# A change to a kernel

A Trainium2 kernel in raw Bass. Each change is traced through the code before it is run; then its result is given, and at the end why.

## The inputs

The reference program's inputs, by name, type and shape:

~~~text
x: float32 [3125, 128]
src: int32 [53125]
dst: int32 [53125]
L0_gnn_Mw: float32 [3, 128, 256]
L0_gnn_Mb: float32 [3, 128]
L0_gnn_Uw: float32 [3, 128, 1664]
L0_gnn_Ub: float32 [3, 128]
L0_gnn_bn_g: float32 [3, 128]
L0_gnn_bn_b: float32 [3, 128]
L0_gnn_mix_w: float32 [3, 128, 128]
L0_gnn_mix_b: float32 [3, 128]
L0_gnn_ln_g: float32 [3, 128]
L0_gnn_ln_b: float32 [3, 128]
~~~

## The kernel

This version passes the check below. Parts that the changes do not touch are left out, as marked.

~~~python
import math
import concourse.bass as bass
from concourse import mybir
from contextlib import ExitStack
FP32 = mybir.dt.float32
BF16 = mybir.dt.bfloat16
I32 = mybir.dt.int32
ALU = mybir.AluOpType
ACT = mybir.ActivationFunctionType
AX = mybir.AxisListType
P = 128
class Signal:
    def __init__(self, sem, per_layer, before=0):
        self.sem, self.per_layer, self.before = sem, per_layer, before
    def at(self, layer, k):
        return layer * self.per_layer + (self.before + k)
class Chain:
    def __init__(self, eng, sem):
        self.eng, self.sem, self.n = eng, sem, 0
    def step(self, ins):
        ins.then_inc(self.sem, 1)
        self.n += 1
    def wait(self):
        self.eng.wait_ge(self.sem, self.n)
    def restart(self):
        if self.n:
            self.wait()
            self.eng.sem_clear(self.sem)
            self.n = 0
# ... lines 30 to 41 left out
def build(nc, x, src, dst, w_pqu, b_qu, w_u, w_mix, v_cols, out):
    N, D = x.shape
    L = w_mix.shape[0]
    E = src.shape[0]
    T = -(-N // P)
    NP = T * P
    LAST = N - (T - 1) * P
    EP, EC = 125, E // 125
    HC = 25
    HCH = EC // HC
    PLAN = slot_plan(N, E, T)
    KW = PLAN[0]
    STRIDE = 8
    WL = KW + STRIDE
    NW = -(-(E // STRIDE + 1) // 16) * 16
    SP_LEN = STRIDE * (NW - 1) + WL
    BINS = 64
    BB = BINS // 4
    GW = 4
    GROUPS = []
# ... lines 62 to 67 left out
    NG = len(GROUPS)
    R = 8
    SQ = 4
# ... lines 71 to 75 left out
    CH = [(c, min(4, T - c)) for c in range(0, T, 4)]
    NC = len(CH)
    INV_N = 1.0 / N
    BN_EPS, LN_EPS, STD_EPS, SLOPE, DELTA = 1e-5, 1e-5, 1e-30, 0.01, 4.0
    ctx = ExitStack()
    with ctx:
        def sb(name, shape, dt=FP32):
            return ctx.enter_context(nc.sbuf_tensor(name, shape, dt))
        def sem(name):
            return ctx.enter_context(nc.semaphore(name))
        src_pad = nc.dram_tensor("src_pad", [SP_LEN], I32).ap()
        windows = nc.dram_tensor("windows", [NW, WL], I32).ap()
        info_dram = nc.dram_tensor("info_by_rank", [NP, 4], I32).ap()
        p_table = nc.dram_tensor("p_table", [NP, D], FP32).ap()
        ident = sb("ident", [P, P])
        ones_d = sb("ones_d", [P, P])
        ones_f = sb("ones_f", [P, P])
        before_f = sb("before_f", [P, P])
        ones_b = sb("ones_b", [P, P], BF16)
        before_b = sb("before_b", [P, P], BF16)
        slot_no = sb("slot_no", [P, T, KW])
# ... lines 97 to 99 left out
        eps_ln = sb("eps_ln", [P, 1])
# ... lines 101 to 125 left out
        hT = sb("hT", [P, NP])
        uT = sb("uT", [P, NP])
        pqu = sb("pqu", [P, T, 3, D])
        w_pqu_sb = sb("w_pqu_sb", [P, 3 * D])
        b_qu_sb = sb("b_qu_sb", [P, 2 * D])
        w_u_sb = sb("w_u_sb", [P, 4, 3 * D])
        w_mix_sb = sb("w_mix_sb", [P, D])
        v_sb = sb("v_sb", [P, 5])
        base = sb("base", [P, 3, T * D])
        flat = base[:, :, :].rearrange("p a f -> p (a f)")
        base_min, base_s1, base_s2 = (base[:, i, :].rearrange("p (t d) -> p t d", d=D) for i in range(3))
        carved = [0]
        def carve(n):
            at = carved[0]
            carved[0] += n
            assert carved[0] <= 3 * T * D
            return flat[:, at:at + n]
# ... lines 143 to 157 left out
        G = sb("G", [P, R, GW * D])
# ... lines 159 to 167 left out
        u_sb = sb("u_sb", [P, 2, D])
        bstats = sb("bstats", [P, T, 6])
        mv = sb("mv", [P, 8])
        cb = sb("cb", [P, 2, 2, 4 * D])
        fstats = sb("fstats", [P, 4, 6])
        fmv = sb("fmv", [P, 2, 4, 2])
        fsd = sb("fsd", [P, 2, 4])
        y_sb = sb("y_sb", [P, 2, 4 * D])
        o_sb = sb("o_sb", [P, 2, 4 * D])
        ps = ctx.enter_context(nc.psum_tensor("ps", [P, 8, 512], FP32))
# ... lines 178 to 221 left out
        u_ready = Signal(sem("update_ready"), T)
        u_turned = Signal(sem("update_turned"), T)
        u_copied = Signal(sem("update_copied"), T)
        bn_var = Signal(sem("bn_variance"), 1)
        bn_sd = Signal(sem("bn_deviation"), 1)
        bn_ready = Signal(sem("bn_ready"), 1)
        uhat = Signal(sem("normalised"), NC)
        mixed = Signal(sem("mixed"), NC)
        biased = Signal(sem("mix_biased"), NC)
        resid = Signal(sem("residual_added"), NC)
        mean_ps = Signal(sem("ln_means"), NC)
        centred = Signal(sem("centred"), NC)
        csq = Signal(sem("centred_squared"), NC)
        var_ps = Signal(sem("ln_variances"), NC)
        ln_log = Signal(sem("ln_logs"), NC)
        ln_sd = Signal(sem("ln_inverse_deviations"), NC)
        scaled = Signal(sem("ln_scaled"), NC)
        affine = Signal(sem("ln_affine"), NC)
        negpart = Signal(sem("negative_part"), NC)
        expd = Signal(sem("exponential"), NC)
        h_ready = Signal(sem("h_ready"), NC, before=NC)
        pqu_ps = Signal(sem("pqu_products"), T, before=T)
        p_copied = Signal(sem("p_copied"), T, before=T)
        qu_copied = Signal(sem("qu_copied"), T, before=T)
        p_scattered = Signal(sem("p_scattered"), 16 * T, before=16 * T)
        f_turned = sem("final_turned")
        f_added = sem("final_added")
        f_var = sem("final_variance")
        f_sd = sem("final_deviation")
        f_done = sem("final_done")
        f_out = [sem(f"outputs_scattered{i}") for i in range(2)]
        def rows_out(c):
            return 16 * sum(CH[i][1] for i in range(c % 2, c + 1, 2))
        block = ctx.enter_context(nc.Block())
        def hot(t):
            return slice(t * P, (t + 1) * P)
        def cols(c):
            t0, nt = CH[c]
            return slice(t0 * P, (t0 + nt) * P)
        def over_bins(ap):
            return ap.rearrange("p (q f) -> p q f", q=4)
        @block.sync
        def _(sp):
            sp.dma_start(dst_i[:, :], dst.rearrange("(p c) -> p c", p=EP)).then_inc(s_dst, 16)
            sp.wait_ge(s_const, 1)
            sp.dma_start(src_pad[0:E].rearrange("(p c) -> p c", p=EP),
                         src.rearrange("(p c) -> p c", p=EP)).then_inc(s_srcp, 16)
            sp.dma_start(src_pad[E:SP_LEN].rearrange("(a c) -> a c", a=1), zeros_i[:, :]).then_inc(s_srcp, 16)
            sp.dma_start(w_pqu_sb[:, :], w_pqu[0]).then_inc(s_wc, 16)
            sp.dma_start(b_qu_sb[:, :], b_qu[0:1, :].to_broadcast([P, 2 * D])).then_inc(s_wc, 16)
            sp.wait_ge(s_srcp, 32)
            sp.dma_start(windows, bass.AP(tensor=src_pad.tensor, offset=0,
                                          ap=[[STRIDE, NW], [1, WL]])).then_inc(s_win, 16)
            sp.wait_ge(s_infod, 16 * T)
            sp.dma_start(info_r[:, :, :], info_dram.rearrange("(t p) f -> p t f", p=P)).then_inc(s_infor, 16)
            def weights(l, last):
                if isinstance(l, int) and l == 0:
                    pass
                sp.dma_start(w_u_sb[:, :, :], w_u[bass.ds(l, 1)].rearrange("a p k f -> (a p) k f")
                             if not isinstance(l, int) else w_u[l]).then_inc(s_wa, 16)
                sp.dma_start(w_mix_sb[:, :], w_mix[bass.ds(l, 1)].rearrange("a p f -> (a p) f")
                             if not isinstance(l, int) else w_mix[l]).then_inc(s_wa, 16)
                sp.dma_start(v_sb[:, :], v_cols[bass.ds(l, 1)].rearrange("a p f -> (a p) f")
                             if not isinstance(l, int) else v_cols[l]).then_inc(s_wa, 16)
            weights(0, False)
            with sp.Fori(0, L - 1) as l:
                sp.wait_ge(pqu_ps.sem, pqu_ps.at(l, 0))
                sp.wait_ge(qu_copied.sem, qu_copied.at(l, 0))
                sp.dma_start(w_pqu_sb[:, :], w_pqu[bass.ds(l + 1, 1)].rearrange("a p f -> (a p) f")).then_inc(s_wc, 16)
                sp.dma_start(b_qu_sb[:, :], b_qu[bass.ds(l + 1, 1), :].to_broadcast([P, 2 * D])).then_inc(s_wc, 16)
                sp.wait_ge(affine.sem, affine.at(l, NC))
                weights(l + 1, True)
        @block.gpsimd
        def _(pool):
            g = nc.gpsimd
            g.memset(zeros_i[:, :], 0).then_inc(s_const, 1)
            g.iota(digits[:, :, :], [[1, P], [0, HC]], base=0, channel_multiplier=0,
                   allow_small_or_imprecise_dtypes=True).then_inc(s_const, 1)
            g.memset(ones_b[:, :], 1.0)
            g.memset(ones_f[:, :], 1.0)
            g.memset(ones_d[:, :], 1.0 / D)
            g.memset(ident[:, :], 0.0)
            g.memset(eps_ln[:, :], LN_EPS)
            g.memset(eps_std[:, :], STD_EPS)
            g.memset(two_c[:, :], 2.0)
            for t in range(T):
                g.memset(plan_sb[:, t:t + 1], float(PLAN[t]))
            g.memset(x_r[:, T - 1, :], 0.0)
            g.iota(slot_no[:, :, :], [[0, T], [1, KW]], base=0, channel_multiplier=0,
                   allow_small_or_imprecise_dtypes=True)
            g.iota(node_no[:, :], [[P, T]], base=0, channel_multiplier=1).then_inc(s_const, 1)
            pool.wait_ge(s_const, 3)
            g.affine_select(out=ident[:, :], in_=ident[:, :], compare_op=ALU.not_equal, fill=1.0,
                            base=0, pattern=[[-1, P]], channel_multiplier=1)
            g.affine_select(out=before_f[:, :], in_=ones_f[:, :], compare_op=ALU.is_gt, fill=0.0,
                            base=0, pattern=[[1, P]], channel_multiplier=-1)
            g.affine_select(out=before_b[:, :], in_=ones_b[:, :], compare_op=ALU.is_gt, fill=0.0,
                            base=0, pattern=[[1, P]], channel_multiplier=-1).then_inc(s_const, 1)
            pool.wait_ge(s_info, 1)
            for t in range(T):
                g.indirect_dma_start(info_dram, bass.IndirectOffsetOnAxis(ap=rank_i[:, t:t + 1], axis=0),
                                     info[:, t, :], None, bounds_check=NP - 1,
                                     oob_is_err=False).then_inc(s_infod, 16)
            pool.wait_ge(s_rows, 1)
            for t in range(T):
                g.indirect_dma_start(x_r[:, t, :], None, x,
                                     bass.IndirectOffsetOnAxis(ap=node_i[:, t:t + 1], axis=0),
                                     bounds_check=N - 1, oob_is_err=False).then_inc(s_xr, 16)
            pool.wait_ge(s_win, 16)
            for t in range(T):
# ... lines 332 to 334 left out
            def scatter_p(l):
                for t in range(T):
                    pool.wait_ge(p_copied.sem, p_copied.at(l, t + 1))
                    pool.sem_inc(s_turn, 1)
                    g.indirect_dma_start(p_table, bass.IndirectOffsetOnAxis(ap=node_i[:, t:t + 1], axis=0),
                                         pqu[:, t, 0, :], None, bounds_check=NP - 1,
                                         oob_is_err=False).then_inc(p_scattered.sem, 16)
# ... lines 342 to 389 left out
        def _(pe):
            mm = nc.tensor.matmul
            cnt = ps[:, 0, 0:T]
            def count(b, first, last):
                for c in range(HC):
                    ins = mm(cnt, hot_lo[:, b, :, c], hot_hi[:, b, :, c],
                             start=first and c == 0, stop=last and c == HC - 1)
                return ins
# ... lines 398 to 414 left out
            for q in range(4):
                mm(ps[:, q, 0:BB * T], before_b[:, :], hb[:, q, :], start=True, stop=True)
                ins = mm(ps[:, 4 + q, 0:BB * T], ones_b[:, :], hb[:, q, :], start=True, stop=True)
            ins.then_inc(s_places, 1)
            for c, (t0, nt) in enumerate(CH):
                if c == 0:
                    pe.wait_ge(s_xr, 16 * T)
                if c >= 2:
                    pe.wait_ge(h_ready.sem, c - 1)
                for i in range(nt):
                    ins = nc.tensor.transpose(ps[:, c % 2, i * D:(i + 1) * D], x_r[:, t0 + i, :], ident[:, :])
                ins.then_inc(s_xT, 1)
            def project(l, t):
                if t == 0:
                    pe.wait_ge(s_wc, 32 * (l + 2))
                if t % 4 == 0:
                    pe.wait_ge(h_ready.sem, h_ready.at(l, t // 4 + 1))
                if t >= 2:
                    pe.wait_ge(p_copied.sem, p_copied.at(l, t - 1))
                    pe.wait_ge(qu_copied.sem, qu_copied.at(l, t - 1))
                mm(ps[:, 4 + t % 2, 0:D], hT[:, hot(t)], w_pqu_sb[:, 0:D], start=True, stop=True)
                mm(ps[:, 6 + t % 2, 0:2 * D], hT[:, hot(t)], w_pqu_sb[:, D:3 * D],
                   start=True, stop=True).then_inc(pqu_ps.sem, 1)
            for t in range(T):
                project(-1, t)
            pe.wait_ge(s_idx, 1)
            nc.tensor.transpose(ps[0:T, 4, 0:P], small[:, 3, :], ident[:, :]).then_inc(s_gT, 1)
            pe.wait_ge(s_most, 1)
            nc.tensor.transpose(ps[0:1, 5, 0:T], extra_t[:, :], ident[0:T, 0:T]).then_inc(s_mostT, 1)
            def stage_a(l):
                for s in range(T + 3):
                    if s < T:
                        for n in tile_groups[s]:
                            _, j, _, nk = GROUPS[n]
                            w = nk * D
                            last = n == tile_groups[s][-1]
                            if j == 0 and s >= 2:
                                pe.wait_ge(sums_read.sem, sums_read.at(l, s - 1))
                            pe.wait_ge(gathered[n % R].sem, gathered[n % R].at(l, slot_before[n]))
                            mm(ps[:, s % 2, 0:w], ident[:, :], G[:, n % R, 0:w], start=j == 0, stop=last)
                            pe.wait_ge(squared.sem, squared.at(l, n + 1))
                            mm(ps[:, 2 + s % 2, 0:w], ident[:, :], sq[:, n % SQ, 0:w], start=j == 0,
                               stop=last).then_inc(pe_used.sem, 1)
                    t = s - 1
                    if 0 <= t < T:
                        pe.wait_ge(std_ready.sem, std_ready.at(l, t + 1))
                        if t >= 2:
                            pe.wait_ge(agg_copied.sem, agg_copied.at(l, t - 1))
                        for i in range(4):
                            ins = nc.tensor.transpose(ps[:, 4 + t % 2, i * D:(i + 1) * D],
                                                      agg[:, t % 2, i * D:(i + 1) * D], ident[:, :])
                        ins.then_inc(agg_turned.sem, 1)
                    t = s - 2
                    if 0 <= t < T:
                        if t == 0:
                            pe.wait_ge(s_wa, 48 * (l + 1))
                        pe.wait_ge(agg_copied.sem, agg_copied.at(l, t + 1))
                        if t >= 1:
                            pe.wait_ge(u_ready.sem, u_ready.at(l, t))
                        for i in range(4):
                            ins = mm(ps[:, 6, 0:3 * D], aggT[:, t % 2, i * D:(i + 1) * D], w_u_sb[:, i, :],
                                     start=i == 0, stop=i == 3)
                        ins.then_inc(z_done.sem, 1)
                    t = s - 3
                    if 0 <= t < T:
                        pe.wait_ge(u_ready.sem, u_ready.at(l, t + 1))
                        if t >= 1:
                            pe.wait_ge(u_copied.sem, u_copied.at(l, t))
                        nc.tensor.transpose(ps[:, 7, 0:D], u_sb[:, t % 2, :], ident[:, :])\
                            .then_inc(u_turned.sem, 1)
            def stage_b(l):
                for s in range(NC + 2):
                    c = s
                    if c < NC:
                        w = CH[c][1] * D
                        pe.wait_ge(uhat.sem, uhat.at(l, c + 1))
                        if c >= 2:
                            pe.wait_ge(biased.sem, biased.at(l, c - 1))
                        mm(ps[:, c % 2, 0:w], w_mix_sb[:, :], uT[:, cols(c)], start=True,
                           stop=True).then_inc(mixed.sem, 1)
                    c = s - 1
                    if 0 <= c < NC:
                        w = CH[c][1] * D
                        pe.wait_ge(resid.sem, resid.at(l, c + 1))
                        if c >= 2:
                            pe.wait_ge(centred.sem, centred.at(l, c - 1))
                        mm(ps[:, 2 + c % 2, 0:w], ones_d[:, :], hT[:, cols(c)], start=True,
                           stop=True).then_inc(mean_ps.sem, 1)
                    c = s - 2
                    if 0 <= c < NC:
                        w = CH[c][1] * D
                        pe.wait_ge(csq.sem, csq.at(l, c + 1))
                        if c >= 2:
                            pe.wait_ge(ln_sd.sem, ln_sd.at(l, c - 1))
                        mm(ps[:, 4 + c % 2, 0:w], ones_d[:, :], cb[:, 1, c % 2, 0:w], start=True,
                           stop=True).then_inc(var_ps.sem, 1)
            with pe.Fori(0, L - 1) as l:
                stage_a(l)
                stage_b(l)
                for t in range(T):
                    project(l, t)
            stage_a(L - 1)
            stage_b(L - 1)
            for c, (t0, nt) in enumerate(CH):
                pe.wait_ge(h_ready.sem, h_ready.at(L - 1, c + 1))
                if c >= 2:
                    pe.wait_ge(f_added, c - 1)
                for i in range(nt):
                    ins = nc.tensor.transpose(ps[:, 6 + c % 2, i * D:(i + 1) * D], hT[:, hot(t0 + i)], ident[:, :])
                ins.then_inc(f_turned, 1)
        @block.scalar
        def _(act):
            f = nc.scalar.activation
            for c in range(NC):
                act.wait_ge(s_xT, c + 1)
                f(hT[:, cols(c)], ps[:, c % 2, 0:CH[c][1] * D], ACT.Copy).then_inc(h_ready.sem, 1)
            def project(l, t):
                act.wait_ge(pqu_ps.sem, pqu_ps.at(l, t + 1))
                f(pqu[:, t, 0, :], ps[:, 4 + t % 2, 0:D], ACT.Copy).then_inc(p_copied.sem, 1)
            for t in range(T):
                project(-1, t)
            act.wait_ge(s_rows, 2)
            act.wait_ge(s_const, 3)
            f(amp[:, :], deg_r[:, :], ACT.Ln, bias=two_c[:, 0:1]).then_inc(s_lnd, 1)
            def stage_a(l):
                for s in range(T + 3):
                    if s < T:
                        for n in tile_groups[s]:
                            w = GROUPS[n][3] * D
                            act.wait_ge(gathered[n % R].sem, gathered[n % R].at(l, slot_before[n]))
                            if n >= SQ:
                                act.wait_ge(pe_used.sem, pe_used.at(l, n - SQ + 1))
                            f(sq[:, n % SQ, 0:w], G[:, n % R, 0:w], ACT.Square).then_inc(squared.sem, 1)
                        act.wait_ge(var_ready.sem, var_ready.at(l, s + 1))
                        f(agg[:, s % 2, 2 * D:3 * D], agg[:, s % 2, 3 * D:4 * D], ACT.Sqrt,
                          bias=eps_std[:, 0:1]).then_inc(std_ready.sem, 1)
                    t = s - 1
                    if 0 <= t < T:
                        act.wait_ge(agg_turned.sem, agg_turned.at(l, t + 1))
                        if t >= 2:
                            act.wait_ge(z_done.sem, z_done.at(l, t - 1))
                        f(aggT[:, t % 2, :], ps[:, 4 + t % 2, :], ACT.Copy).then_inc(agg_copied.sem, 1)
                    t = s - 3
                    if 0 <= t < T:
                        act.wait_ge(u_turned.sem, u_turned.at(l, t + 1))
                        f(uT[:, hot(t)], ps[:, 7, 0:D], ACT.Copy).then_inc(u_copied.sem, 1)
                act.wait_ge(bn_var.sem, bn_var.at(l, 1))
                f(mv[:, 3:4], mv[:, 2:3], ACT.Sqrt).then_inc(bn_sd.sem, 1)
            def stage_b(l, next_layer):
                nc.scalar.preload_act_table_set("natural_log_exp_and_others")
                act.wait_ge(bn_ready.sem, bn_ready.at(l, 1))
                for s in range(NC + 2):
                    c = s
                    if c < NC:
                        w = CH[c][1] * D
                        f(uT[:, cols(c)], uT[:, cols(c)], ACT.Identity, scale=mv[:, 4:5],
                          bias=mv[:, 6:7]).then_inc(uhat.sem, 1)
                        act.wait_ge(mixed.sem, mixed.at(l, c + 1))
                        if c >= 2:
                            act.wait_ge(resid.sem, resid.at(l, c - 1))
                        f(cb[:, 0, c % 2, 0:w], ps[:, c % 2, 0:w], ACT.Identity,
                          bias=v_sb[:, 2:3]).then_inc(biased.sem, 1)
                    c = s - 1
                    if 0 <= c < NC:
                        w = CH[c][1] * D
                        act.wait_ge(centred.sem, centred.at(l, c + 1))
                        if c >= 2:
                            act.wait_ge(scaled.sem, scaled.at(l, c - 1))
                        f(cb[:, 1, c % 2, 0:w], hT[:, cols(c)], ACT.Square).then_inc(csq.sem, 1)
                    c = s - 2
                    if 0 <= c < NC:
                        w = CH[c][1] * D
                        act.wait_ge(var_ps.sem, var_ps.at(l, c + 1))
                        f(cb[:, 1, c % 2, 0:w], ps[:, 4 + c % 2, 0:w], ACT.Ln,
                          bias=eps_ln[:, 0:1]).then_inc(ln_log.sem, 1)
                        act.wait_ge(ln_log.sem, ln_log.at(l, c + 1))
                        f(cb[:, 1, c % 2, 0:w], cb[:, 1, c % 2, 0:w], ACT.Exp,
                          scale=-0.5).then_inc(ln_sd.sem, 1)
                for s in range(NC + 2):
                    c = s
                    if c < NC:
                        act.wait_ge(scaled.sem, scaled.at(l, c + 1))
                        f(hT[:, cols(c)], hT[:, cols(c)], ACT.Identity, scale=v_sb[:, 3:4],
                          bias=v_sb[:, 4:5]).then_inc(affine.sem, 1)
                    c = s - 1
                    if 0 <= c < NC:
                        w = CH[c][1] * D
                        act.wait_ge(negpart.sem, negpart.at(l, c + 1))
                        f(cb[:, 0, c % 2, 0:w], cb[:, 0, c % 2, 0:w], ACT.Exp).then_inc(expd.sem, 1)
                    c = s - 2
                    if next_layer and 0 <= c < NC:
                        for t in range(CH[c][0], CH[c][0] + CH[c][1]):
                            project(l, t)
            with act.Fori(0, L - 1) as l:
                stage_a(l)
                stage_b(l, True)
            stage_a(L - 1)
            stage_b(L - 1, False)
            for c, (t0, nt) in enumerate(CH):
                act.wait_ge(f_var, c + 1)
                f(fsd[:, c % 2, 0:nt], fmv[:, c % 2, 0:nt, 1], ACT.Sqrt, bias=eps_ln[:, 0:1]).then_inc(f_sd, 1)
        @block.vector
        def _(dve):
            v = nc.vector
            ch = Chain(dve, s_dch)
            TT, TS, STT = v.tensor_tensor, v.tensor_scalar, v.scalar_tensor_tensor
# ... lines 621 to 627 left out
            def hots(b, at):
                lo = digit_b[:, 0:1, bass.ds(at, HC)]
                hi = digit_b[:, 1:2, bass.ds(at, HC)]
                TT(hot_lo[:, b, :, :], digits[0:EP, :, :], lo.to_broadcast([EP, P, HC]), ALU.is_equal)
                TT(hot_hi[:, b, :, :], digits[0:EP, 0:T, :], hi.to_broadcast([EP, T, HC]),
                   ALU.is_equal).then_inc(s_digits, 1)
# ... lines 634 to 696 left out
            def project(l, t):
                if t == 0:
                    dve.wait_ge(s_wc, 32 * (l + 2))
                dve.wait_ge(pqu_ps.sem, pqu_ps.at(l, t + 1))
                TT(pqu[:, t, 1:3, :].rearrange("p a d -> p (a d)"), ps[:, 6 + t % 2, 0:2 * D], b_qu_sb[:, :],
                   ALU.add).then_inc(qu_copied.sem, 1)
# ... lines 703 to 709 left out
            def win(b, w, o=0):
                return win_f[:, b, :].rearrange("p (t k) -> p t k", k=WL)[:, :, o:o + w]
            def per_node(ap, w):
                return ap.rearrange("p (t a) -> p t a", a=1).to_broadcast([P, T, w])
# ... lines 714 to 788 left out
            def open_bases():
                own = pqu[:, :, 0, :]
                weight = self_w[:, :].rearrange("p (t a) -> p t a", a=1).to_broadcast([P, T, D])
                ch.step(v.tensor_copy(base_min, own))
                ch.step(TT(base_s1, own, weight, ALU.mult))
                ch.wait()
                ch.step(TT(base_s2, base_s1, own, ALU.mult))
                ch.wait()
# ... lines 797 to 799 left out
                def of_tile(ap, t):
                    return ap[:, bass.ds(t, 1)]
                def row(ap, t):
                    return ap[:, bass.ds(t, 1), :].rearrange("p a d -> p (a d)")
# ... lines 804 to 843 left out
            def finals(l, t):
                A = agg[:, t % 2, :]
# ... lines 846 to 849 left out
                def four(ap):
                    return ap.rearrange("p (k d) -> p d k", k=GW)
# ... lines 852 to 873 left out
            def combine(l, t):
                U = u_sb[:, t % 2, :]
# ... lines 876 to 883 left out
            def stage_a(l):
                dve.wait_ge(p_scattered.sem, p_scattered.at(l, 0))
                open_bases()
                extras(l)
                for s in range(T + 4):
                    if s < T:
                        groups(l, s)
                        finals(l, s)
                    if 0 <= s - 2 < T:
                        combine(l, s - 2)
                    t = s - 4
                    if 0 <= t < T:
                        dve.wait_ge(u_copied.sem, u_copied.at(l, t + 1))
                        n = P if t < T - 1 else LAST
                        ch.step(v.bn_stats(bstats[:, t, :], uT[:, t * P:t * P + n]))
                ch.wait()
                ch.step(v.bn_aggr(mv[:, 0:2], bstats[:, :, :].rearrange("p t s -> p (t s)")))
                ch.wait()
                TS(mv[:, 2:3], mv[:, 1:2], INV_N, BN_EPS, ALU.mult, ALU.add).then_inc(bn_var.sem, 1)
                dve.wait_ge(s_wa, 48 * (l + 1))
                dve.wait_ge(bn_sd.sem, bn_sd.at(l, 1))
                ch.step(v.reciprocal(mv[:, 5:6], mv[:, 3:4]))
                ch.wait()
                ch.step(STT(mv[:, 4:5], mv[:, 5:6], math.sqrt(INV_N), v_sb[:, 0:1], ALU.mult, ALU.mult))
                ch.wait()
                ch.step(TT(mv[:, 7:8], mv[:, 0:1], mv[:, 4:5], ALU.mult))
                ch.wait()
                TT(mv[:, 6:7], v_sb[:, 1:2], mv[:, 7:8], ALU.subtract).then_inc(bn_ready.sem, 1)
            def stage_b(l, next_layer):
                for s in range(NC + 2):
                    c = s
                    if c < NC:
                        w = CH[c][1] * D
                        t_c = cb[:, 0, c % 2, 0:w]
                        dve.wait_ge(biased.sem, biased.at(l, c + 1))
                        ch.step(STT(t_c, t_c, SLOPE, t_c, ALU.mult, ALU.max))
                        ch.wait()
                        TT(hT[:, cols(c)], hT[:, cols(c)], t_c, ALU.add).then_inc(resid.sem, 1)
                    c = s - 1
                    if 0 <= c < NC:
                        w = CH[c][1] * D
                        dve.wait_ge(mean_ps.sem, mean_ps.at(l, c + 1))
                        TT(hT[:, cols(c)], hT[:, cols(c)], ps[:, 2 + c % 2, 0:w], ALU.subtract)\
                            .then_inc(centred.sem, 1)
                    c = s - 2
                    if 0 <= c < NC:
                        w = CH[c][1] * D
                        sd = cb[:, 1, c % 2, 0:w]
                        dve.wait_ge(ln_sd.sem, ln_sd.at(l, c + 1))
                        TT(hT[:, cols(c)], hT[:, cols(c)], sd, ALU.mult).then_inc(scaled.sem, 1)
                for s in range(NC + 2):
                    c = s
                    if c < NC:
                        w = CH[c][1] * D
                        dve.wait_ge(affine.sem, affine.at(l, c + 1))
                        TS(cb[:, 0, c % 2, 0:w], hT[:, cols(c)], 0.0, None, ALU.min).then_inc(negpart.sem, 1)
                    c = s - 1
                    if 0 <= c < NC:
                        w = CH[c][1] * D
                        dve.wait_ge(expd.sem, expd.at(l, c + 1))
                        ch.step(STT(hT[:, cols(c)], hT[:, cols(c)], 0.0, cb[:, 0, c % 2, 0:w], ALU.max, ALU.add))
                        ch.wait()
                        TS(hT[:, cols(c)], hT[:, cols(c)], -1.0, None, ALU.add).then_inc(h_ready.sem, 1)
                    c = s - 2
                    if next_layer and 0 <= c < NC:
                        for t in range(CH[c][0], CH[c][0] + CH[c][1]):
                            project(l, t)
            with dve.Fori(0, L - 1) as l:
                stage_a(l)
                stage_b(l, True)
                ch.restart()
            stage_a(L - 1)
            stage_b(L - 1, False)
            for c, (t0, nt) in enumerate(CH):
                w = nt * D
                dve.wait_ge(f_turned, c + 1)
                TT(y_sb[:, c % 2, 0:w], ps[:, 6 + c % 2, 0:w],
                   x_r[:, t0:t0 + nt, :].rearrange("p t d -> p (t d)"), ALU.add).then_inc(f_added, 1)
                dve.wait_ge(f_added, c + 1)
                for i in range(nt):
                    ch.step(v.bn_stats(fstats[:, i, :], y_sb[:, c % 2, i * D:(i + 1) * D]))
                ch.wait()
                for i in range(nt):
                    ins = v.bn_aggr(fmv[:, c % 2, i, :], fstats[:, i, :])
                ins.then_inc(f_var, 1)
                dve.wait_ge(f_var, c + 1)
                dve.wait_ge(f_sd, c + 1)
                ch.step(v.reciprocal(fsd[:, c % 2, 0:nt], fsd[:, c % 2, 0:nt]))
                ch.wait()
                if c >= 2:
                    dve.wait_ge(f_out[c % 2], rows_out(c - 2))
                for i in range(nt):
                    TS(o_sb[:, c % 2, i * D:(i + 1) * D], y_sb[:, c % 2, i * D:(i + 1) * D],
                       fmv[:, c % 2, i, 0:1], fsd[:, c % 2, i:i + 1], ALU.subtract, ALU.mult).then_inc(f_done, 1)
def kernel(x, src, dst, L0_gnn_Mw, L0_gnn_Mb, L0_gnn_Uw, L0_gnn_Ub, L0_gnn_bn_g, L0_gnn_bn_b,
           L0_gnn_mix_w, L0_gnn_mix_b, L0_gnn_ln_g, L0_gnn_ln_b):
    import numpy as np
    import concourse.bacc as bacc
    from concourse.bass_utils import run_bass_kernel_spmd
    Mw, Uw, mix = (np.asarray(a) for a in (L0_gnn_Mw, L0_gnn_Uw, L0_gnn_mix_w))
    L, D = Mw.shape[0], Mw.shape[1]
    w_pqu = np.concatenate([Mw[:, :, :D], Mw[:, :, D:], Uw[:, :, :D]], axis=1).transpose(0, 2, 1)
    b_qu = np.concatenate([np.asarray(L0_gnn_Mb), np.asarray(L0_gnn_Ub)], axis=1)
    w_u = Uw[:, :, D:].reshape(L, D, 3, 4, D).transpose(0, 4, 3, 2, 1).reshape(L, D, 4, 3 * D)
    v_cols = np.stack([np.asarray(a) for a in (L0_gnn_bn_g, L0_gnn_bn_b, L0_gnn_mix_b, L0_gnn_ln_g,
                                               L0_gnn_ln_b)], axis=2)
    arrays = {"x": np.asarray(x), "src": np.asarray(src), "dst": np.asarray(dst), "w_pqu": w_pqu, "b_qu": b_qu,
              "w_u": w_u, "w_mix": mix.transpose(0, 2, 1), "v_cols": v_cols}
    arrays = {k: np.ascontiguousarray(a) for k, a in arrays.items()}
    nc = bacc.Bacc("TRN2", target_bir_lowering=False, num_devices=1)
    args = [nc.dram_tensor(f"in_{k}", a.shape, mybir.dt.from_np(a.dtype), kind="ExternalInput").ap()
            for k, a in arrays.items()]
    out = nc.dram_tensor("out_h", arrays["x"].shape, FP32, kind="ExternalOutput").ap()
    build(nc, *args, out)
    r = run_bass_kernel_spmd(nc, [{f"in_{k}": a for k, a in arrays.items()}], core_ids=[0])
    return r.results[0]["out_h"]
~~~

## The check

Each version is built for the chip and then run in the instruction-level simulator with its race detector on. The run must end, and the outputs must be finite and agree with the reference within bounds. A version can fail by a data race, a semaphore race, a deadlock, NaN or inf, wrong values, a read of memory that it has not written, or a refusal by the build. The simulator fills memory that was never written with NaN and refuses most reads of bytes that still belong to an earlier tile. The race detector takes semaphore waits and drains, with what follows from them, as order. Queue order serves between TensorE's matmuls and transposes, except in the row-tile case below; on another engine it does not order a compute instruction's write after an earlier compute instruction's read, whatever the distance. It also counts as data races, when nothing orders them, two engines on one PSUM bank and 32-partition quadrant, reads included; two matmuls from different row tiles of one tiling mode into one bank and quadrant; and two Pool instructions in which different Q7 cores both read or both write the same 16 partitions, the cores being counted from each operand's start partition. A wait on an engine's compute instruction covers its earlier compute instructions. Most reads of SBUF or PSUM bytes last written under another tensor's name are refused, padding included.

## Change 1, to the kernel above

~~~diff
--- before.py
+++ after.py
@@ -90,6 +90,7 @@
         ident = sb("ident", [P, P])
         ones_d = sb("ones_d", [P, P])
         ones_f = sb("ones_f", [P, P])
+        centre = sb("centre", [P, P])
         before_f = sb("before_f", [P, P])
         ones_b = sb("ones_b", [P, P], BF16)
         before_b = sb("before_b", [P, P], BF16)
@@ -130,6 +131,8 @@
         b_qu_sb = sb("b_qu_sb", [P, 2 * D])
         w_u_sb = sb("w_u_sb", [P, 4, 3 * D])
         w_mix_sb = sb("w_mix_sb", [P, D])
+        w_mix_bn = sb("w_mix_bn", [P, D])
+        mix_bias = sb("mix_bias", [P, 1])
         v_sb = sb("v_sb", [P, 5])
         base = sb("base", [P, 3, T * D])
         flat = base[:, :, :].rearrange("p a f -> p (a f)")
@@ -168,7 +171,7 @@
         u_sb = sb("u_sb", [P, 2, D])
         bstats = sb("bstats", [P, T, 6])
         mv = sb("mv", [P, 8])
-        cb = sb("cb", [P, 2, 2, 4 * D])
+        cb = sb("cb", [P, 3, 2, 4 * D])
         fstats = sb("fstats", [P, 4, 6])
         fmv = sb("fmv", [P, 2, 4, 2])
         fsd = sb("fsd", [P, 2, 4])
@@ -222,21 +225,21 @@
         u_ready = Signal(sem("update_ready"), T)
         u_turned = Signal(sem("update_turned"), T)
         u_copied = Signal(sem("update_copied"), T)
+        bn_ready = Signal(sem("bn_folded"), 1)
         bn_var = Signal(sem("bn_variance"), 1)
-        bn_sd = Signal(sem("bn_deviation"), 1)
-        bn_ready = Signal(sem("bn_ready"), 1)
-        uhat = Signal(sem("normalised"), NC)
+        s_bnlog = sem("bn_log")
+        bn_sd = Signal(sem("bn_inverse_deviation"), 1)
+        bias_ps = Signal(sem("mix_bias_product"), 1)
+        bias_ready = Signal(sem("mix_bias_ready"), 1)
         mixed = Signal(sem("mixed"), NC)
         biased = Signal(sem("mix_biased"), NC)
-        resid = Signal(sem("residual_added"), NC)
-        mean_ps = Signal(sem("ln_means"), NC)
+        leaked = Signal(sem("leaky"), NC)
         centred = Signal(sem("centred"), NC)
         csq = Signal(sem("centred_squared"), NC)
         var_ps = Signal(sem("ln_variances"), NC)
         ln_log = Signal(sem("ln_logs"), NC)
         ln_sd = Signal(sem("ln_inverse_deviations"), NC)
-        scaled = Signal(sem("ln_scaled"), NC)
-        affine = Signal(sem("ln_affine"), NC)
+        normed = Signal(sem("ln_normed"), NC)
         negpart = Signal(sem("negative_part"), NC)
         expd = Signal(sem("exponential"), NC)
         h_ready = Signal(sem("h_ready"), NC, before=NC)
@@ -247,7 +250,8 @@
         f_turned = sem("final_turned")
         f_added = sem("final_added")
         f_var = sem("final_variance")
-        f_sd = sem("final_deviation")
+        f_log = sem("final_logs")
+        f_sd = sem("final_inverse_deviations")
         f_done = sem("final_done")
         f_out = [sem(f"outputs_scattered{i}") for i in range(2)]
         def rows_out(c):
@@ -289,7 +293,7 @@
                 sp.wait_ge(qu_copied.sem, qu_copied.at(l, 0))
                 sp.dma_start(w_pqu_sb[:, :], w_pqu[bass.ds(l + 1, 1)].rearrange("a p f -> (a p) f")).then_inc(s_wc, 16)
                 sp.dma_start(b_qu_sb[:, :], b_qu[bass.ds(l + 1, 1), :].to_broadcast([P, 2 * D])).then_inc(s_wc, 16)
-                sp.wait_ge(affine.sem, affine.at(l, NC))
+                sp.wait_ge(negpart.sem, negpart.at(l, NC))
                 weights(l + 1, True)
         @block.gpsimd
         def _(pool):
@@ -301,6 +305,7 @@
             g.memset(ones_f[:, :], 1.0)
             g.memset(ones_d[:, :], 1.0 / D)
             g.memset(ident[:, :], 0.0)
+            g.memset(centre[:, :], -1.0 / D)
             g.memset(eps_ln[:, :], LN_EPS)
             g.memset(eps_std[:, :], STD_EPS)
             g.memset(two_c[:, :], 2.0)
@@ -312,6 +317,8 @@
             g.iota(node_no[:, :], [[P, T]], base=0, channel_multiplier=1).then_inc(s_const, 1)
             pool.wait_ge(s_const, 3)
             g.affine_select(out=ident[:, :], in_=ident[:, :], compare_op=ALU.not_equal, fill=1.0,
+                            base=0, pattern=[[-1, P]], channel_multiplier=1)
+            g.affine_select(out=centre[:, :], in_=centre[:, :], compare_op=ALU.not_equal, fill=1.0 - 1.0 / D,
                             base=0, pattern=[[-1, P]], channel_multiplier=1)
             g.affine_select(out=before_f[:, :], in_=ones_f[:, :], compare_op=ALU.is_gt, fill=0.0,
                             base=0, pattern=[[1, P]], channel_multiplier=-1)
@@ -432,9 +439,8 @@
                 if t >= 2:
                     pe.wait_ge(p_copied.sem, p_copied.at(l, t - 1))
                     pe.wait_ge(qu_copied.sem, qu_copied.at(l, t - 1))
-                mm(ps[:, 4 + t % 2, 0:D], hT[:, hot(t)], w_pqu_sb[:, 0:D], start=True, stop=True)
-                mm(ps[:, 6 + t % 2, 0:2 * D], hT[:, hot(t)], w_pqu_sb[:, D:3 * D],
-                   start=True, stop=True).then_inc(pqu_ps.sem, 1)
+                mm(ps[:, 6 + t % 2, 0:3 * D], hT[:, hot(t)], w_pqu_sb[:, :], start=True,
+                   stop=True).then_inc(pqu_ps.sem, 1)
             for t in range(T):
                 project(-1, t)
             pe.wait_ge(s_idx, 1)
@@ -482,46 +488,54 @@
                             pe.wait_ge(u_copied.sem, u_copied.at(l, t))
                         nc.tensor.transpose(ps[:, 7, 0:D], u_sb[:, t % 2, :], ident[:, :])\
                             .then_inc(u_turned.sem, 1)
-            def stage_b(l):
-                for s in range(NC + 2):
+            def stage_b(l, next_layer):
+                pe.wait_ge(bn_ready.sem, bn_ready.at(l, 1))
+                mm(ps[:, 7, 0:1], w_mix_sb[:, :], mv[:, 6:7], start=True, stop=True).then_inc(bias_ps.sem, 1)
+                for s in range(NC + 3):
                     c = s
                     if c < NC:
                         w = CH[c][1] * D
-                        pe.wait_ge(uhat.sem, uhat.at(l, c + 1))
                         if c >= 2:
                             pe.wait_ge(biased.sem, biased.at(l, c - 1))
-                        mm(ps[:, c % 2, 0:w], w_mix_sb[:, :], uT[:, cols(c)], start=True,
+                        mm(ps[:, c % 2, 0:w], w_mix_bn[:, :], uT[:, cols(c)], start=True,
                            stop=True).then_inc(mixed.sem, 1)
                     c = s - 1
                     if 0 <= c < NC:
                         w = CH[c][1] * D
-                        pe.wait_ge(resid.sem, resid.at(l, c + 1))
                         if c >= 2:
-                            pe.wait_ge(centred.sem, centred.at(l, c - 1))
-                        mm(ps[:, 2 + c % 2, 0:w], ones_d[:, :], hT[:, cols(c)], start=True,
-                           stop=True).then_inc(mean_ps.sem, 1)
+                            pe.wait_ge(normed.sem, normed.at(l, c - 1))
+                        mm(ps[:, 2 + c % 2, 0:w], centre[:, :], hT[:, cols(c)], start=True, stop=False)
+                        pe.wait_ge(leaked.sem, leaked.at(l, c + 1))
+                        mm(ps[:, 2 + c % 2, 0:w], centre[:, :], cb[:, 0, c % 2, 0:w], start=False,
+                           stop=True).then_inc(centred.sem, 1)
                     c = s - 2
                     if 0 <= c < NC:
                         w = CH[c][1] * D
                         pe.wait_ge(csq.sem, csq.at(l, c + 1))
                         if c >= 2:
-                            pe.wait_ge(ln_sd.sem, ln_sd.at(l, c - 1))
+                            pe.wait_ge(normed.sem, normed.at(l, c - 1))
                         mm(ps[:, 4 + c % 2, 0:w], ones_d[:, :], cb[:, 1, c % 2, 0:w], start=True,
                            stop=True).then_inc(var_ps.sem, 1)
+                    c = s - 3
+                    if c >= 0 and next_layer:
+                        for t in range(CH[c][0], CH[c][0] + CH[c][1]):
+                            project(l, t)
+                    if c >= 0 and not next_layer:
+                        t0, nt = CH[c]
+                        pe.wait_ge(h_ready.sem, h_ready.at(l, c + 1))
+                        if c == 0:
+                            pe.wait_ge(bias_ready.sem, bias_ready.at(l, 1))
+                        if c >= 2:
+                            pe.wait_ge(f_added, c - 1)
+                        for i in range(nt):
+                            ins = nc.tensor.transpose(ps[:, 6 + c % 2, i * D:(i + 1) * D], hT[:, hot(t0 + i)],
+                                                      ident[:, :])
+                        ins.then_inc(f_turned, 1)
             with pe.Fori(0, L - 1) as l:
                 stage_a(l)
-                stage_b(l)
-                for t in range(T):
-                    project(l, t)
+                stage_b(l, True)
             stage_a(L - 1)
-            stage_b(L - 1)
-            for c, (t0, nt) in enumerate(CH):
-                pe.wait_ge(h_ready.sem, h_ready.at(L - 1, c + 1))
-                if c >= 2:
-                    pe.wait_ge(f_added, c - 1)
-                for i in range(nt):
-                    ins = nc.tensor.transpose(ps[:, 6 + c % 2, i * D:(i + 1) * D], hT[:, hot(t0 + i)], ident[:, :])
-                ins.then_inc(f_turned, 1)
+            stage_b(L - 1, False)
         @block.scalar
         def _(act):
             f = nc.scalar.activation
@@ -530,7 +544,7 @@
                 f(hT[:, cols(c)], ps[:, c % 2, 0:CH[c][1] * D], ACT.Copy).then_inc(h_ready.sem, 1)
             def project(l, t):
                 act.wait_ge(pqu_ps.sem, pqu_ps.at(l, t + 1))
-                f(pqu[:, t, 0, :], ps[:, 4 + t % 2, 0:D], ACT.Copy).then_inc(p_copied.sem, 1)
+                f(pqu[:, t, 0, :], ps[:, 6 + t % 2, 0:D], ACT.Copy).then_inc(p_copied.sem, 1)
             for t in range(T):
                 project(-1, t)
             act.wait_ge(s_rows, 2)
@@ -558,29 +572,29 @@
                     if 0 <= t < T:
                         act.wait_ge(u_turned.sem, u_turned.at(l, t + 1))
                         f(uT[:, hot(t)], ps[:, 7, 0:D], ACT.Copy).then_inc(u_copied.sem, 1)
-                act.wait_ge(bn_var.sem, bn_var.at(l, 1))
-                f(mv[:, 3:4], mv[:, 2:3], ACT.Sqrt).then_inc(bn_sd.sem, 1)
             def stage_b(l, next_layer):
                 nc.scalar.preload_act_table_set("natural_log_exp_and_others")
-                act.wait_ge(bn_ready.sem, bn_ready.at(l, 1))
-                for s in range(NC + 2):
+                act.wait_ge(bn_var.sem, bn_var.at(l, 1))
+                f(mv[:, 3:4], mv[:, 2:3], ACT.Ln).then_inc(s_bnlog, 1)
+                act.wait_ge(s_bnlog, l + 1)
+                f(mv[:, 5:6], mv[:, 3:4], ACT.Exp, scale=-0.5).then_inc(bn_sd.sem, 1)
+                act.wait_ge(bias_ready.sem, bias_ready.at(l, 1))
+                for s in range(NC + 3):
                     c = s
                     if c < NC:
                         w = CH[c][1] * D
-                        f(uT[:, cols(c)], uT[:, cols(c)], ACT.Identity, scale=mv[:, 4:5],
-                          bias=mv[:, 6:7]).then_inc(uhat.sem, 1)
                         act.wait_ge(mixed.sem, mixed.at(l, c + 1))
                         if c >= 2:
-                            act.wait_ge(resid.sem, resid.at(l, c - 1))
+                            act.wait_ge(centred.sem, centred.at(l, c - 1))
                         f(cb[:, 0, c % 2, 0:w], ps[:, c % 2, 0:w], ACT.Identity,
-                          bias=v_sb[:, 2:3]).then_inc(biased.sem, 1)
+                          bias=mix_bias[:, 0:1]).then_inc(biased.sem, 1)
                     c = s - 1
                     if 0 <= c < NC:
                         w = CH[c][1] * D
                         act.wait_ge(centred.sem, centred.at(l, c + 1))
                         if c >= 2:
-                            act.wait_ge(scaled.sem, scaled.at(l, c - 1))
-                        f(cb[:, 1, c % 2, 0:w], hT[:, cols(c)], ACT.Square).then_inc(csq.sem, 1)
+                            act.wait_ge(normed.sem, normed.at(l, c - 1))
+                        f(cb[:, 1, c % 2, 0:w], ps[:, 2 + c % 2, 0:w], ACT.Square).then_inc(csq.sem, 1)
                     c = s - 2
                     if 0 <= c < NC:
                         w = CH[c][1] * D
@@ -590,29 +604,23 @@
                         act.wait_ge(ln_log.sem, ln_log.at(l, c + 1))
                         f(cb[:, 1, c % 2, 0:w], cb[:, 1, c % 2, 0:w], ACT.Exp,
                           scale=-0.5).then_inc(ln_sd.sem, 1)
-                for s in range(NC + 2):
-                    c = s
-                    if c < NC:
-                        act.wait_ge(scaled.sem, scaled.at(l, c + 1))
-                        f(hT[:, cols(c)], hT[:, cols(c)], ACT.Identity, scale=v_sb[:, 3:4],
-                          bias=v_sb[:, 4:5]).then_inc(affine.sem, 1)
-                    c = s - 1
-                    if 0 <= c < NC:
-                        w = CH[c][1] * D
                         act.wait_ge(negpart.sem, negpart.at(l, c + 1))
-                        f(cb[:, 0, c % 2, 0:w], cb[:, 0, c % 2, 0:w], ACT.Exp).then_inc(expd.sem, 1)
-                    c = s - 2
-                    if next_layer and 0 <= c < NC:
+                        f(cb[:, 2, c % 2, 0:w], cb[:, 2, c % 2, 0:w], ACT.Exp).then_inc(expd.sem, 1)
+                    c = s - 3
+                    if c >= 0 and next_layer:
                         for t in range(CH[c][0], CH[c][0] + CH[c][1]):
                             project(l, t)
+                    if c >= 0 and not next_layer:
+                        nt = CH[c][1]
+                        act.wait_ge(f_var, c + 1)
+                        f(fsd[:, c % 2, 0:nt], fmv[:, c % 2, 0:nt, 1], ACT.Ln, bias=eps_ln[:, 0:1]).then_inc(f_log, 1)
+                        act.wait_ge(f_log, c + 1)
+                        f(fsd[:, c % 2, 0:nt], fsd[:, c % 2, 0:nt], ACT.Exp, scale=-0.5).then_inc(f_sd, 1)
             with act.Fori(0, L - 1) as l:
                 stage_a(l)
                 stage_b(l, True)
             stage_a(L - 1)
             stage_b(L - 1, False)
-            for c, (t0, nt) in enumerate(CH):
-                act.wait_ge(f_var, c + 1)
-                f(fsd[:, c % 2, 0:nt], fmv[:, c % 2, 0:nt, 1], ACT.Sqrt, bias=eps_ln[:, 0:1]).then_inc(f_sd, 1)
         @block.vector
         def _(dve):
             v = nc.vector
@@ -902,59 +910,16 @@
                 TS(mv[:, 2:3], mv[:, 1:2], INV_N, BN_EPS, ALU.mult, ALU.add).then_inc(bn_var.sem, 1)
                 dve.wait_ge(s_wa, 48 * (l + 1))
                 dve.wait_ge(bn_sd.sem, bn_sd.at(l, 1))
-                ch.step(v.reciprocal(mv[:, 5:6], mv[:, 3:4]))
-                ch.wait()
                 ch.step(STT(mv[:, 4:5], mv[:, 5:6], math.sqrt(INV_N), v_sb[:, 0:1], ALU.mult, ALU.mult))
                 ch.wait()
+                ch.step(TS(w_mix_bn[:, :], w_mix_sb[:, :], mv[:, 4:5], None, ALU.mult))
                 ch.step(TT(mv[:, 7:8], mv[:, 0:1], mv[:, 4:5], ALU.mult))
                 ch.wait()
                 TT(mv[:, 6:7], v_sb[:, 1:2], mv[:, 7:8], ALU.subtract).then_inc(bn_ready.sem, 1)
-            def stage_b(l, next_layer):
-                for s in range(NC + 2):
-                    c = s
-                    if c < NC:
-                        w = CH[c][1] * D
-                        t_c = cb[:, 0, c % 2, 0:w]
-                        dve.wait_ge(biased.sem, biased.at(l, c + 1))
-                        ch.step(STT(t_c, t_c, SLOPE, t_c, ALU.mult, ALU.max))
-                        ch.wait()
-                        TT(hT[:, cols(c)], hT[:, cols(c)], t_c, ALU.add).then_inc(resid.sem, 1)
-                    c = s - 1
-                    if 0 <= c < NC:
-                        w = CH[c][1] * D
-                        dve.wait_ge(mean_ps.sem, mean_ps.at(l, c + 1))
-                        TT(hT[:, cols(c)], hT[:, cols(c)], ps[:, 2 + c % 2, 0:w], ALU.subtract)\
-                            .then_inc(centred.sem, 1)
-                    c = s - 2
-                    if 0 <= c < NC:
-                        w = CH[c][1] * D
-                        sd = cb[:, 1, c % 2, 0:w]
-                        dve.wait_ge(ln_sd.sem, ln_sd.at(l, c + 1))
-                        TT(hT[:, cols(c)], hT[:, cols(c)], sd, ALU.mult).then_inc(scaled.sem, 1)
-                for s in range(NC + 2):
-                    c = s
-                    if c < NC:
-                        w = CH[c][1] * D
-                        dve.wait_ge(affine.sem, affine.at(l, c + 1))
-                        TS(cb[:, 0, c % 2, 0:w], hT[:, cols(c)], 0.0, None, ALU.min).then_inc(negpart.sem, 1)
-                    c = s - 1
-                    if 0 <= c < NC:
-                        w = CH[c][1] * D
-                        dve.wait_ge(expd.sem, expd.at(l, c + 1))
-                        ch.step(STT(hT[:, cols(c)], hT[:, cols(c)], 0.0, cb[:, 0, c % 2, 0:w], ALU.max, ALU.add))
-                        ch.wait()
-                        TS(hT[:, cols(c)], hT[:, cols(c)], -1.0, None, ALU.add).then_inc(h_ready.sem, 1)
-                    c = s - 2
-                    if next_layer and 0 <= c < NC:
-                        for t in range(CH[c][0], CH[c][0] + CH[c][1]):
-                            project(l, t)
-            with dve.Fori(0, L - 1) as l:
-                stage_a(l)
-                stage_b(l, True)
-                ch.restart()
-            stage_a(L - 1)
-            stage_b(L - 1, False)
-            for c, (t0, nt) in enumerate(CH):
+                dve.wait_ge(bias_ps.sem, bias_ps.at(l, 1))
+                TT(mix_bias[:, :], ps[:, 7, 0:1], v_sb[:, 2:3], ALU.add).then_inc(bias_ready.sem, 1)
+            def finish(c):
+                t0, nt = CH[c]
                 w = nt * D
                 dve.wait_ge(f_turned, c + 1)
                 TT(y_sb[:, c % 2, 0:w], ps[:, 6 + c % 2, 0:w],
@@ -964,17 +929,51 @@
                     ch.step(v.bn_stats(fstats[:, i, :], y_sb[:, c % 2, i * D:(i + 1) * D]))
                 ch.wait()
                 for i in range(nt):
-                    ins = v.bn_aggr(fmv[:, c % 2, i, :], fstats[:, i, :])
-                ins.then_inc(f_var, 1)
-                dve.wait_ge(f_var, c + 1)
+                    ch.step(v.bn_aggr(fmv[:, c % 2, i, :], fstats[:, i, :]))
+                ch.wait()
+                dve.sem_inc(f_var, 1)
                 dve.wait_ge(f_sd, c + 1)
-                ch.step(v.reciprocal(fsd[:, c % 2, 0:nt], fsd[:, c % 2, 0:nt]))
-                ch.wait()
                 if c >= 2:
                     dve.wait_ge(f_out[c % 2], rows_out(c - 2))
                 for i in range(nt):
                     TS(o_sb[:, c % 2, i * D:(i + 1) * D], y_sb[:, c % 2, i * D:(i + 1) * D],
                        fmv[:, c % 2, i, 0:1], fsd[:, c % 2, i:i + 1], ALU.subtract, ALU.mult).then_inc(f_done, 1)
+            def stage_b(l, next_layer):
+                for s in range(NC + 3):
+                    c = s - 3
+                    if c >= 0:
+                        w = CH[c][1] * D
+                        dve.wait_ge(expd.sem, expd.at(l, c + 1))
+                        STT(hT[:, cols(c)], cb[:, 2, c % 2, 0:w], -1.0, hT[:, cols(c)], ALU.add, ALU.max)\
+                            .then_inc(h_ready.sem, 1)
+                    c = s
+                    if c < NC:
+                        w = CH[c][1] * D
+                        t_c = cb[:, 0, c % 2, 0:w]
+                        dve.wait_ge(biased.sem, biased.at(l, c + 1))
+                        STT(t_c, t_c, SLOPE, t_c, ALU.mult, ALU.max).then_inc(leaked.sem, 1)
+                    c = s - 2
+                    if 0 <= c < NC:
+                        w = CH[c][1] * D
+                        sd = cb[:, 1, c % 2, 0:w]
+                        dve.wait_ge(ln_sd.sem, ln_sd.at(l, c + 1))
+                        TT(hT[:, cols(c)], ps[:, 2 + c % 2, 0:w], sd, ALU.mult).then_inc(normed.sem, 1)
+                        dve.wait_ge(normed.sem, normed.at(l, c + 1))
+                        ch.step(TS(hT[:, cols(c)], hT[:, cols(c)], v_sb[:, 3:4], v_sb[:, 4:5], ALU.mult, ALU.add))
+                        ch.wait()
+                        TS(cb[:, 2, c % 2, 0:w], hT[:, cols(c)], 0.0, None, ALU.min).then_inc(negpart.sem, 1)
+                    c = s - 3
+                    if c >= 0 and next_layer:
+                        for t in range(CH[c][0], CH[c][0] + CH[c][1]):
+                            project(l, t)
+                    if c >= 0 and not next_layer:
+                        finish(c)
+            with dve.Fori(0, L - 1) as l:
+                stage_a(l)
+                stage_b(l, True)
+                ch.restart()
+            stage_a(L - 1)
+            stage_b(L - 1, False)
 def kernel(x, src, dst, L0_gnn_Mw, L0_gnn_Mb, L0_gnn_Uw, L0_gnn_Ub, L0_gnn_bn_g, L0_gnn_bn_b,
            L0_gnn_mix_w, L0_gnn_mix_b, L0_gnn_ln_g, L0_gnn_ln_b):
     import numpy as np
~~~

### Trace

1. The hunks, in order.
- SBUF: new `centre` [P,P], `w_mix_bn` [P,D], `mix_bias` [P,1]; `cb` grows from two planes to three.
- Semaphores: `uhat`, `resid`, `mean_ps`, `scaled`, `affine` go. `s_bnlog`, `bias_ps`, `bias_ready`, `leaked`, `normed`, `f_log` come.
- Sync: the weight reload waits on `negpart` instead of `affine`.
- Pool: memset and `affine_select` of `centre`.
- PE `project`: one matmul of 3*D columns into bank 6 + t%2, in place of two into banks 4 + t%2 and 6 + t%2.
- PE `stage_b`: bias product in bank 7, centring in banks 2/3 by two matmuls, variance in 4/5, `project` or final transposes in banks 6/7.
- ACT: `project` reads bank 6 + t%2; Ln/Exp replace Sqrt; `expd` works in `cb[:, 2]`; final logs are added.
- DVE: folded weights, bias sum, `finish`, and a rewritten `stage_b`. The hunks jump from old line 618 to 902, both with an offset of +8, so nothing between changes.

2. `centre`. It is set to -1/D, and the diagonal is filled with 1 - 1/D. The memset precedes the iota that carries the third `s_const` increment, and `pool.wait_ge(s_const, 3)` covers it. The select comes before the increment on `before_b`. The matrix is I - J/D, symmetric, so it serves directly as the stationary operand. The PE wait on the constants is in left-out lines.

3. Batch-norm folding. `w_mix_bn` row k is `w_mix_sb` row k times `mv[:, 4:5]`, which scales the contraction partition, as required. It is a `ch.step`, and the following `ch.wait()` comes before `bn_ready`. The bias product contracts `w_mix_sb` with `mv[:, 6:7]` into `ps[:, 7, 0:1]`, after `bn_ready`. DVE waits for `bias_ps` and adds `v_sb[:, 2:3]`. Bank 7's last stage-A reader is ACT at `u_copied` value T; DVE waited for that before its last `bn_stats`, so `bn_ready` carries it. `mv[:, 5:6]` is now exp(-0.5 ln(var)), written by ACT before `bn_sd`. The algebra agrees.

4. Can chunk buffers be reused too early? For c = 2, ACT's write of `cb[:, 0, 0]` waits `centred.at(l, 1)`, so the matmul reading chunk 0 is done. The write of `cb[:, 1, 0]` waits `normed.at(l, 1)`. Centring bank 2 waits the same `normed`; this covers ACT's Square and DVE's multiply, since Square leads through `csq`, `var_ps` and `ln_sd` to `normed`. For `cb[:, 2, 0]`, the chunk-0 reader is the STT of trip 3; the chunk-2 write is in trip 4, after a `ch.wait()` on a later DVE instruction, which covers that STT. These places hold.

5. Does the accumulation in banks 2/3 break? The first matmul has `start=True`, the second `start=False` to the same columns, with no other group of that bank between them. The Trainium skill's page "PSUM — Partial Sum Buffer" states that a matmul without the clear flag adds where the bit is set; the pair sums hT and the leaky part. hT is overwritten only after `ln_sd`, downstream of both.

6. Do the trips deadlock? At trip 2, ACT needs `negpart` of chunk 0. DVE gives it in its trip 2 after `biased` of chunk 2, which ACT issued earlier in the same trip. At trip 3, PE's projection needs `h_ready` of chunk 0; DVE gives that at the top of its trip 3 after `expd` of chunk 0, from ACT trip 2. `project(l, 2)` needs the copies of t = 0, which ACT and DVE make at the end of their trip 3, after waits PE has already satisfied. No cycle is found in the printed stage B.

7. The projection layout. PE writes `mm(ps[:, 6 + t % 2, 0:3 * D], hT[:, hot(t)], w_pqu_sb[:, :], ...)`. The host concatenates P, Q, U, so bank 6 for t = 0 holds P in columns 0:128, Q in 128:256, U in 256:384. That is 384 fp32 columns, 1536 bytes, inside one bank. ACT reads `ps[:, 6 + t % 2, 0:D]`, which is P and is right.

8. What does DVE read? Its `project` is unchanged: `TT(pqu[:, t, 1:3, :]..., ps[:, 6 + t % 2, 0:2 * D], b_qu_sb[:, :], ALU.add)`. Columns 0:256 used to be Q and U; they are now P and Q. So the Q plane receives P plus the message bias and the U plane receives Q plus the update bias. The values are finite and wrong for every tile.

9. Are the two readers of that bank ordered? Before the change ACT read bank 4 + t%2 and DVE bank 6 + t%2. Now, for t = 0, ACT waits `pqu_ps.at(l, 1)` and reads bank 6, partitions 0-127. DVE waits `pqu_ps.at(l, 1)` and reads bank 6, partitions 0-127. ACT does not wait on `qu_copied`, and DVE's `project` does not wait on `p_copied`. PE waits for both only before tile t + 2, which orders the next writer and not the two readers. For t = 1 the same holds in bank 7, and for the last tile T-1 in bank 6 + (T-1)%2.

10. Could earlier chunk traffic order them in the loop? At trip 3 DVE takes `ln_sd` of chunk 1 and ACT takes `negpart` of chunk 1, all before their projections. Both reads follow PE's increment, and no later signal runs from one read to the other. The pair is therefore concurrent in every layer of the loop. The prologue's DVE call is left out, but ACT's side there has only the `pqu_ps` wait. The same skill page says two different engines on one bank and quadrant collide, reads against reads included, and that an access to different columns of the bank still collides.

11. Remaining places. The reload after `negpart.at(l, NC)` follows DVE's last use of `v_sb` columns 3 and 4, and PE's use of `w_mix_sb` is upstream. In `finish`, `dve.sem_inc(f_var, 1)` follows `ch.wait()`, so the statistics have landed. For chunk 1 the final transpose writes bank 7, after `h_ready` and after DVE has read the bias. SBUF grows by about 5 KiB per partition; the total cannot be formed from the printed lines.

12. Weighing. Two faults arise from the merged projection: unordered ACT and DVE reads of one PSUM bank and its quadrants, and DVE's stale column range. Both are certain on every schedule. The bank conflict is met as the tiles are projected, while wrong values show only when outputs are compared. The forecast is a data race reported on bank 6 or 7 between the ACT copy and the DVE add.

Verdict before the run: it fails with a data race (chance of passing: 2 in 100).

### Result

The version failed with a data race.

~~~text
PsumBankConflict: PSUM bank conflict (core 0): Activation READ(ps) and the earlier DVE READ(ps) both use PSUM bank 6, partitions 0-31, and nothing orders them: the earlier instruction is DVE instruction #71 and engine Activation is only synchronized with DVE instructions through #61.
Prior Instruction I-8986 : DVE TensorTensor wait:S[pqu_products]>=1 out=[dt.float32@pqu_set+128:[[9600, 128], [1, 256]]] in=[dt.float32@ps_set+3072:[[4096, 128], [1, 256]], dt.float32@b_qu_sb_set:[[256, 128], [1, 256]]] op=AluOpType.add  update:S[qu_copied]++1
Current Instruction I-7015 : ACT Activation wait:S[pqu_products]>=1 out=[dt.float32@pqu_set:[[9600, 128], [1, 128]]] in=[dt.float32@ps_set+3072:[[4096, 128], [1, 128]], 0, 1, 0] func=ActivationFunctionType.Copy  update:S[p_copied]++1
~~~

## Trying a fix

Step 9 found this fault: DVE #71 and the ACT copy both read bank 6 after `pqu_products` >= 1. DVE must wait for that tile's `p_copied`. The message's DVE input at ps_set+3072 over 256 columns also confirms step 8, so the operand must become `D:3 * D`.

~~~diff
--- before.py
+++ after.py
@@ -707,5 +707,6 @@
                     dve.wait_ge(s_wc, 32 * (l + 2))
                 dve.wait_ge(pqu_ps.sem, pqu_ps.at(l, t + 1))
-                TT(pqu[:, t, 1:3, :].rearrange("p a d -> p (a d)"), ps[:, 6 + t % 2, 0:2 * D], b_qu_sb[:, :],
+                dve.wait_ge(p_copied.sem, p_copied.at(l, t + 1))
+                TT(pqu[:, t, 1:3, :].rearrange("p a d -> p (a d)"), ps[:, 6 + t % 2, D:3 * D], b_qu_sb[:, :],
                    ALU.add).then_inc(qu_copied.sem, 1)
             for t in range(T):
~~~

The wait puts ACT's read of each tile before DVE's, and PE already waits for both before reusing the bank at t + 2. ACT's copy needs nothing from DVE's same projection, so no cycle appears. The new columns are Q and U, matching the bias. The left-out prologue calls and the rest of the rewritten stage B could still hide a second fault, but its printed waits hold; a pass is likely. Chance of passing: 88 in 100.

The patched version passed the check.

The run confirms that the wait and the new columns together pass the check; it was not run on a chip, and neither line was tested alone. The patch cures the fault and keeps the merged matmul. It gives up the overlap of ACT's copy and DVE's add for one tile. DVE's `pqu_ps` wait is now implied by its `p_copied` wait. The printed code shows no other place to mend; the prologue's DVE calls are in left-out lines, and for them only the passing run speaks.

## Why change 1 failed

The rule that decides the case is in the message and in the Trainium skill's page "PSUM — Partial Sum Buffer": two engines on one bank and quadrant conflict, two reads included. Before the change, separate banks protected the two reads, 4 + t%2 for ACT and 6 + t%2 for DVE.

A chip could be harmed as well, where the two reads overlap in time: the page measured a ScalarE read with a VectorE read in one bank and quadrant as raising the collision error and mostly returning wrong data.

The trace in hindsight. The forecast was right. Steps 9 and 10 decided it, and they hold.

Step 10 left the prologue's DVE call open because its lines are left out. The message settles it: the pair is the first tile's, both waiting for 1.

Step 8's second fault, the stale column range, is supported by the DVE operand in the message. Its wrong values were not seen in a run, since the conflict stopped the version first. The patched version does not have it: DVE reads columns `D:3 * D`, where Q and U lie.

To carry over. When matmul outputs read by different engines are merged into one PSUM bank on the same 32-partition quadrants, check that a semaphore orders the readers against each other, and that each reader's column range follows the new layout.
